# A change to a kernel

A Trainium2 kernel in raw Bass. Each change is traced through the code before it is run; then its result is given, and at the end why.

## The inputs

The reference program's inputs, by name, type and shape:

~~~text
x: float32 [2, 256, 128]
ctx_1024: float32 [2, 512, 128]
L0_attn_sink_bias: float32 []
L0_attn_Wq: float32 [128, 128]
L0_attn_bq: float32 [128]
L0_attn_Wk: float32 [32, 128]
L0_attn_bk: float32 [32]
L0_attn_Wv: float32 [32, 128]
L0_attn_bv: float32 [32]
L0_attn_Wo: float32 [128, 128]
L0_attn_bo: float32 [128]
L0_xattn_Wq: float32 [128, 128]
L0_xattn_Wk: float32 [128, 128]
L0_xattn_Wv: float32 [128, 128]
L0_xattn_Wo: float32 [128, 128]
L0_ffn_router_weight: float32 [8, 128]
L0_ffn_router_bias: float32 [8]
L0_ffn_gate_up_proj: float32 [8, 128, 512]
L0_ffn_gate_up_bias: float32 [8, 512]
L0_ffn_down_proj: float32 [8, 256, 128]
L0_ffn_down_bias: float32 [8, 128]
~~~

## The kernel

This version passes the check below. Parts that the changes do not touch are left out, as marked.

~~~python
import numpy as np
import concourse.bass as bass
from concourse import mybir
from contextlib import ExitStack
P = 128
B, S, D = 2, 256, 128
T = B * S
NT = T // P
SK = 512
NKT = SK // P
H1, KV, HD1, WIN = 8, 2, 16, 32
H2, HD2 = 16, 8
NE, FI = 8, 256
NC = FI // P
TERMS = 6
SLOTS = 8
NPARTS = 3
NPAIR = H2 // 2
QUADS = 4
UNITS = B * QUADS
STEPS = 4 * UNITS
LAG2 = 8
LAGV = 2
RING = 4
LAST = STEPS + LAG2 + LAGV + 1
NX = B * NE
AHEAD = 4
FFN_FROM = STEPS
EPS = 1e-5
ONES2 = float(np.uint32(0x3F803F80).view(np.float32))
MASKED = -1e30
STRIP = (P, P + WIN)
HB = (4, 3)
VC = 2 * HD1
Q_PARTS = (0, 0, 0, 1, 1, 2)
K_PARTS = (0, 1, 2, 0, 1, 0)
PACK1 = dict(ident=P, wq=P, wk=P, wv=P, bq=1, bk=1, sink=1, head=H1, wo=P, bv=P, bo=D)
PACK2 = dict(wq=P, wk=P, wv=P, wo=P, wr=NE, br=NE, gub=4 * NE, iota=NE)
def columns(pack):
    at, out = 0, {}
    for name, n in pack.items():
        out[name] = (at, at + n)
        at += n
    return out, at
def build(nc, x, ctxT, pack1, pack2, maskc, gu, dn, db, out):
    fp32, bf16, u32 = mybir.dt.float32, mybir.dt.bfloat16, mybir.dt.uint32
    ALU, ACT, AX = mybir.AluOpType, mybir.ActivationFunctionType, mybir.AxisListType
    c1, n1 = columns(PACK1)
    c2, n2 = columns(PACK2)
    with ExitStack() as ctx:
        def sb(name, shape, dt=fp32):
            return ctx.enter_context(nc.sbuf_tensor(name, shape, dt))
        def sem(name):
            return ctx.enter_context(nc.semaphore(name))
        xs = sb("xs", [P, NT, D])
        xbo = sb("xbo", [P, NT, D])
        w1 = sb("w1", [P, n1])
        w2 = sb("w2", [P, n2])
        msk = sb("msk", [P, 4 * P + 3 * STRIP[1] + P], bf16)
        ctx_sb = sb("ctx_sb", [P, B * SK])
        db_sb = sb("db_sb", [NE, D])
        stats = sb("stats", [P, 3, NT, 6])
        mv = sb("mv", [P, 3, NT, 2])
        veps = sb("veps", [P, 3, NT])
        mhalf = sb("mhalf", [P, NT])
        rstd = sb("rstd", [P, 3, NT])
        xn = sb("xn", [P, 3, NT, D])
        xnT = sb("xnT", [P, 3, T])
        qT = sb("qT", [P, T])
        kT = sb("kT", [P, T])
        vpad = sb("vpad", [P, NT, H1, VC])
        vspill = sb("vspill", [WIN, B, H1, VC])
        negm1 = sb("negm1", [P, NT, H1])
        rmax1 = sb("rmax1", [P, NT, H1])
# ... lines 75 to 81 left out
        x1 = sb("x1", [P, NT, D])
# ... lines 83 to 100 left out
        x2 = sb("x2", [P, NT, D])
# ... lines 102 to 126 left out
        wcol = lambda name: w1[:, c1[name][0]:c1[name][1]]
        xcol = lambda name: w2[:, c2[name][0]:c2[name][1]]
        identf = wcol("ident")
        mask_at = (msk[:, 0:4 * P], msk[:, 4 * P:4 * P + 3 * STRIP[1]])
        identb = msk[:, 4 * P + 3 * STRIP[1]:]
        ps = ctx.enter_context(nc.psum_tensor("ps", [P, 8, 512], fp32))
        psb = lambda b: ps[:, b, :]
        d_x, d_w1, d_msk, d_ctx, d_w2, d_gu, d_dn = (sem(n) for n in
                                                     ("d_x", "d_w1", "d_msk", "d_ctx", "d_w2", "d_gu", "d_dn"))
# ... lines 136 to 140 left out
        ones_ready = sem("ones_ready")
        vzeroed = sem("vzeroed")
        chain = sem("chain")
        pchain = sem("pchain")
        kmid_ready = sem("kmid_ready")
        var_ready, rstd_ready, xn_ready, xbo_ready = sem("var_ready"), sem("rstd_ready"), sem("xn_ready"), sem("xbo_ready")
        xnT_ps, xnT_ready = sem("xnT_ps"), sem("xnT_ready")
        kv2_ps = sem("kv2_ps")
        khi_ready, kres_ready, kparts_ready, vaug_ready = (sem("khi_ready"), sem("kres_ready"), sem("kparts_ready"), sem("vaug_ready"))
        qkv1_ps = sem("qkv1_ps")
        qT_ready, kT_ready, kexp_ready, vpad_ready = sem("qT_ready"), sem("kT_ready"), sem("kexp_ready"), sem("vpad_ready")
        s1_ps, negm1_ready, p1_ready, esink_ready, pn1_ready = (sem("s1_ps"), sem("negm1_ready"), sem("p1_ready"), sem("esink_ready"), sem("pn1_ready"))
        spill_ready = sem("spill_ready")
        pT1_ps, pT1a_ready, pT1b_ready = sem("pT1_ps"), sem("pT1a_ready"), sem("pT1b_ready")
        q2_ps, qhi_ready, qres_ready, qparts_ready = sem("q2_ps"), sem("qhi_ready"), sem("qres_ready"), sem("qparts_ready")
        s2_ps, m2_ready = sem("s2_ps"), sem("m2_ready")
        gu3_ready, th_ready, u3_ready, bup_ready = sem("gu3_ready"), sem("th_ready"), sem("u3_ready"), sem("bup_ready")
        nmq_ready = sem("nmq_ready")
        m7_full, m7_read = sem("m7_full"), sem("m7_read")
# ... lines 160 to 166 left out
        turned_at = lambda g: (g - LAG2 - LAGV - 4) // 4 if g >= LAG2 + LAGV + 4 and (g - LAG2 - LAGV) % 4 == 0 else None
        def uses_at(g):
            out = [("o1", 3), ("y1", 3)] if g == 3 else []
            if g % 4 == 1 and 4 <= g < STEPS + 4:
                out.append(("maxima", g // 4 - 1))
            if turned_at(g) is not None:
                out.append(("outputs", turned_at(g)))
            return out + [u for at, u in ((5, ("xn2", 1)), (6, ("q2", 1)), (27, ("o2T", 0)), (28, ("y2", 0)), (31, ("xn3", 0)),
                                          (32, ("router", 0)), (35, ("cwT", 0)), (36, ("bias", 0))) if at == g]
        chunk_at = {**{FFN_FROM + n: n for n in range(NC * AHEAD)}, **{40:8,41:9,43:10}}
        CHUNKS_IN_STEPS = len(chunk_at)
        LATE = {11: ("o2T", 1), 12: ("y2", 1), 15: ("xn3", 1), 18: ("router", 1), 22: ("cwT", 1), 24: ("bias", 1)}
        Y2_CHUNK, ROUTER_CHUNK = (n for n in sorted(LATE) if LATE[n][0] in ("y2", "router"))
        USES = [("q1", 0), ("o1", 0), ("y1", 0), ("o1", 1), ("y1", 1), ("xn2", 0), ("q2", 0), ("o1", 2), ("y1", 2)] + [u for g in range(LAST + 1) for u in uses_at(g)] + [LATE[n] for n in sorted(LATE)]
        use = {u: k for k, u in enumerate(USES)}
        heads_of_bank = lambda k: [(i, min(i + HB[k], H1)) for i in range(0, H1, HB[k])]
        s1_bank = lambda t: (0, 2, 0, 4)[t]
        s2_bank = lambda g: 2 - 2 * (g % 2)
        M7 = 7
        unit = lambda u: (u // QUADS, u % QUADS)
        @block.sync
        def _(sp):
            sp.dma_start(xs[:, :, :], x.rearrange("(t p) d -> p t d", p=P)).then_inc(d_x, 16)
            sp.dma_start(w1[:, :], pack1).then_inc(d_w1, 16)
            sp.dma_start(msk[:, :], maskc).then_inc(d_msk, 16)
            sp.dma_start(gu_sb[:, :, :], gu.rearrange("e p n -> p e n")).then_inc(d_gu, 16)
            sp.dma_start(dn_sb[:, :, :, :], dn.rearrange("e (c p) d -> p e c d", p=P)).then_inc(d_dn, 16)
            sp.dma_start(db_sb[:, :], db).then_inc(d_dn, 16)
            sp.wait_ge(khi_ready, 2)
            sp.wait_ge(kmid_ready, 1)
            sp.wait_ge(kparts_ready, 4)
            sp.wait_ge(ones_ready, 1)
            for pair in range(NPAIR):
                sp.dma_start(kst[:, pair, :], kparts[2 * pair * HD2:2 * (pair + 1) * HD2, :, :]).then_inc(d_kst[pair // 2], 16)
            def stack_queries(b, pairs):
                sp.wait_ge(qparts_ready, 2 * (b + 1))
                sp.wait_ge(m7_read, use["q2", b] + 1)
                sp.wait_ge(ones_ready, 2)
                sp.wait_ge(zeroed, 4)
                for pair in pairs:
                    for s in range(2):
                        h = 2 * pair + s
                        sp.dma_start(qst[64 * s:64 * (s + 1), pair, b, s, :],
                                     qparts[h * HD2:(h + 1) * HD2, :, b * S:(b + 1) * S]).then_inc(d_qst[b * NPAIR + pair], 16)
            def stack_maxima(u):
                b, quad = unit(u)
                sp.wait_ge(m7_read, use["maxima", u] + 1)
                for s in range(2):
                    sp.dma_start(qst[64 * s + TERMS:64 * (s + 1):SLOTS, 2 * quad:2 * quad + 2, b, s, :],
                                 nmp[2 * HD2 * s:2 * HD2 * (s + 1), u % 2, :]).then_inc(d_nm[u], 16)
            stack_queries(0, range(NPAIR))
            stack_maxima(0)
            stack_maxima(1)
            stack_queries(1, range(0, 4))
            stack_maxima(2)
            stack_queries(1, range(4, NPAIR))
            for u in range(3, UNITS):
                stack_maxima(u)
            for b in range(B):
                sp.wait_ge(acc_ready, 2 * (b + 1))
                sp.dma_start(out[b * S:(b + 1) * S, :].rearrange("(t p) d -> p t d", p=P), acc[:, 2 * b:2 * b + 2, :]).then_inc(d_out, 16)
            sp.wait_ge(d_out, 16 * B)
        def split_max(pool, u):
            b, quad = unit(u)
            m = m2[:, 2 * b:2 * b + 2, 4 * quad:4 * quad + 4].rearrange("p i (g s) -> p i s g", s=2)
            k = u % 2
            pool.wait_ge(m2_ready, 4 * (u + 1))
            if u == 0:
                pool.wait_ge(ones_ready, 3)
            if u >= 2:
                pool.wait_ge(m7_full, use["maxima", u - 2] + 1)
            nc.gpsimd.tensor_scalar(nmf[:, :, :, :], m, -1.0, None, ALU.mult).then_inc(pchain, 1)
            pool.wait_ge(pchain, 4 * u + 1)
            nc.gpsimd.tensor_copy(nmq[:, k, :, :, 0, :], nmf[:, :, :, :]).then_inc(pchain, 1)
            pool.wait_ge(pchain, 4 * u + 2)
            nc.gpsimd.tensor_tensor(nmr[:, :, :, :], nmf[:, :, :, :], nmq[:, k, :, :, 0, :], ALU.subtract).then_inc(pchain, 1)
            pool.wait_ge(pchain, 4 * u + 3)
            nc.gpsimd.tensor_copy(nmq[:, k, :, :, 1, :], nmr[:, :, :, :]).then_inc(pchain, 1)
            pool.wait_ge(pchain, 4 * u + 4)
            nc.gpsimd.tensor_tensor(nmq[:, k, :, :, 2, :], nmr[:, :, :, :], nmq[:, k, :, :, 1, :], ALU.subtract).then_inc(nmq_ready, 1)
        def gate_times_up(pool, n):
            pool.wait_ge(g1_ready, n + 1)
            pool.wait_ge(u3_ready, n + 1)
            if n >= 2:
                pool.wait_ge(act_ready, n - 1)
            nc.gpsimd.tensor_tensor(gu3[:, n % 2, :], g1[:, n % 2, :], u3[:, n % 2, :], ALU.mult).then_inc(gu3_ready, 1)
        @block.gpsimd
        def _(pool):
            nc.gpsimd.memset(mhalf[:, :], -0.5).then_inc(zeroed, 1)
            nc.gpsimd.memset(vaug[:, :, :, :], 0.0).then_inc(zeroed, 1)
            pool.wait_ge(var_ready, 1)
            pool.wait_ge(zeroed, 2)
            nc.gpsimd.tensor_tensor(rstd[:, 0, :], veps[:, 0, :], mhalf[:, :], ALU.pow).then_inc(rstd_ready, 1)
            nc.gpsimd.memset(vaug[:, :, :, HD2:HD2 + 1], 1.0).then_inc(zeroed, 1)
            nc.gpsimd.memset(kparts[:, TERMS:SLOTS, :].rearrange("p a b -> p (a b)").bitcast(fp32), ONES2).then_inc(ones_ready, 1)
            nc.gpsimd.memset(qparts[:, TERMS:SLOTS, :].rearrange("p a b -> p (a b)").bitcast(fp32), 0.0).then_inc(ones_ready, 1)
            nc.gpsimd.memset(nmq[:, :, :, :, :, :].rearrange("p a b c d e -> p (a b c d e)").bitcast(fp32), 0.0).then_inc(ones_ready, 1)
            nc.gpsimd.memset(qst[:, :, :, :, :].rearrange("p a b c d -> p (a b c d)").bitcast(fp32), 0.0).then_inc(zeroed, 1)
            pool.wait_ge(d_x, 16)
            pool.wait_ge(d_w1, 16)
            nc.gpsimd.tensor_tensor(xbo[:, :, :], xs[:, :, :], wcol("bo").unsqueeze(1).to_broadcast([P, NT, D]), ALU.add).then_inc(xbo_ready, 1)
            pool.wait_ge(kres_ready, 1)
            nc.gpsimd.tensor_copy(kparts[:, 1, :], kres[:, :]).then_inc(kmid_ready, 1)
            nc.gpsimd.tensor_copy(kparts[:, 4, :], kres[:, :]).then_inc(kparts_ready, 1)
            pool.wait_ge(kmid_ready, 1)
            nc.gpsimd.tensor_tensor(kparts[:, 2, :], kres[:, :], kparts[:, 1, :], ALU.subtract).then_inc(kparts_ready, 1)
            pool.wait_ge(d_w2, 16)
            nc.gpsimd.tensor_scalar(bup[:, :], xcol("gub"), 1.0, None, ALU.add).then_inc(bup_ready, 1)
            for k, (n, b) in enumerate(((1, 0), (1, 1), (2, 0), (2, 1))):
                if k == 1:
                    split_max(pool, 0)
                if k == 2:
                    for u in range(1, UNITS - 1):
                        split_max(pool, u)
                if k == 3:
                    split_max(pool, UNITS - 1)
                    for chunk in range(Y2_CHUNK):
                        gate_times_up(pool, chunk)
                pool.wait_ge(var_ready, 2 + k)
                nc.gpsimd.tensor_tensor(rstd[:, n, 2 * b:2 * b + 2], veps[:, n, 2 * b:2 * b + 2], mhalf[:, 0:2], ALU.pow).then_inc(rstd_ready, 1)
            for n in range(Y2_CHUNK, NX * NC):
                gate_times_up(pool, n)
        @block.scalar
        def _(act):
            act.dma_start(ctx_sb[:, :], ctxT).then_inc(d_ctx, 16)
            act.dma_start(w2[:, :], pack2).then_inc(d_w2, 16)
            act.wait_ge(xnT_ps, 1)
            nc.scalar.activation(xnT[:, 0, :], psb(6), ACT.Copy).then_inc(xnT_ready, 1)
            act.wait_ge(qkv1_ps, 1)
            nc.scalar.activation(kT[:, :], psb(0), ACT.Identity, bias=wcol("bk")).then_inc(kT_ready, 1)
            def context_keys():
                act.wait_ge(kv2_ps, 1)
                for c in range(2):
                    nc.scalar.activation(kparts[:, 0, c * 512:(c + 1) * 512], psb(5 + c), ACT.Copy).then_inc(khi_ready, 1)
            def context_values():
                act.wait_ge(khi_ready, 2)
                for j, term in enumerate((3, 5)):
                    nc.scalar.activation(kparts[:, term, :], kparts[:, 0, :], ACT.Copy).then_inc(kparts_ready, 1)
                act.wait_ge(kv2_ps, 2)
                act.wait_ge(zeroed, 3)
                for c in range(2):
                    nc.scalar.activation(vaug[:, 4 * c:4 * c + 4, :, 0:HD2],
                                         psb(5 + c).rearrange("p (t h d) -> p t h d", t=4, d=HD2), ACT.Copy).then_inc(vaug_ready, 1)
            def softmax1(t):
                k = t % 2
                act.wait_ge(negm1_ready, t + 1)
                for i, (h0, h1) in enumerate(heads_of_bank(k)):
                    for h in range(h0, h1):
                        src = ps[:, s1_bank(t) + i, (h - h0) * STRIP[k]:(h - h0 + 1) * STRIP[k]]
                        if t >= 2 and h == 0:
                            act.wait_ge(pn1_ready, t - 1)
                        nc.scalar.activation(p1[:, k, h, 0:STRIP[k]], src, ACT.Exp, bias=negm1[:, t, h:h + 1],
                                             accum_out=sums1[:, t, h:h + 1]).then_inc(p1_ready, 1)
                nc.scalar.activation(esink[:, t, :], negm1[:, t, :], ACT.Exp, bias=wcol("sink")).then_inc(esink_ready, 1)
            def pT1_half(t):
                act.wait_ge(pT1_ps, t + 1)
                if t >= 2:
                    act.wait_ge(m7_full, use["o1", t - 2] + 1)
                nc.scalar.activation(pT1[:, t % 2, 0:4, :], psb(s1_bank(t)).rearrange("p (h q) -> p h q", h=4), ACT.Copy).then_inc(pT1a_ready, 1)
            def turn1(t):
                act.wait_ge(m7_full, use["o1", t] + 1)
                nc.scalar.activation(oT1[:, t % 2, :], ps[:, M7, 0:P], ACT.Copy).then_inc(m7_read, 1)
            def single(kind, b):
                k = use[kind, b]
                cols = slice(b * S, (b + 1) * S)
                if kind in ("xn2", "o2T", "xn3"):
                    dst = {"xn2": xnT[:, 1, cols], "o2T": o2T[:, cols], "xn3": xnT[:, 2, cols]}[kind]
                    act.wait_ge(m7_full, k + 1)
                    nc.scalar.activation(dst, ps[:, M7, 0:S], ACT.Copy).then_inc(m7_read, 1)
                if kind == "q2":
                    act.wait_ge(m7_full, k + 1)
                    nc.scalar.activation(qparts[:, 0:3, cols], ps[:, M7, 0:S].unsqueeze(1).to_broadcast([P, 3, S]), ACT.Copy).then_inc(qhi_ready, 1)
                if kind == "router":
                    act.wait_ge(lg_ready, b + 1)
                    nc.scalar.activation(ex[:, 2 * b:2 * b + 2, :], lg[:, 2 * b:2 * b + 2, :], ACT.Exp).then_inc(ex_ready, 1)
            softmax1(0)
# ... lines 343 to 355 left out
            def exponentials(g):
                if g >= RING:
                    act.wait_ge(pv_step, g - RING + 1)
                for pair in range(2):
                    n = 2 * g + pair
                    act.wait_ge(st_ps, n + 1)
                    nc.scalar.activation(pT2[:, g % RING, 2 * pair:2 * pair + 2, :],
                                         psb(4 + n % 2).rearrange("p (s q) -> p s q", s=2), ACT.Exp,
                                         scale=float(HD2) ** -0.5).then_inc(p2_ready, 1)
            def out_quad(u):
                act.wait_ge(pv_step, 4 * u + 4)
                if u >= 2:
                    act.wait_ge(m7_full, use["outputs", u - 2] + 1)
                nc.scalar.activation(oq[:, u % 2, :], ps[:, 6, 0:S], ACT.Copy).then_inc(oq_ready, 1)
            def max_rows(u):
                act.wait_ge(m7_full, use["maxima", u] + 1)
                if u >= 2:
                    act.wait_ge(d_nm[u - 2], 16 * 2)
                nc.scalar.activation(nmp[:, u % 2, :], ps[0:4 * HD2, M7, 0:S], ACT.Copy).then_inc(m7_read, 1)
            def expert_half(n):
                bias_u = bup[:, 4 * (n // NC % NE) + NC + n % NC:4 * (n // NC % NE) + NC + n % NC + 1]
                act.wait_ge(u_ps, n + 1)
                if n == 0:
                    act.wait_ge(bup_ready, 1)
                if n >= 2:
                    act.wait_ge(u3_ready, n - 1)
                nc.scalar.activation(u1[:, n % 2, :], ps[:, 2 + n % 2, 0:S], ACT.Identity, bias=bias_u).then_inc(u1_ready, 1)
                act.wait_ge(g1_ready, n + 1)
                if n >= 2:
                    act.wait_ge(act_ready, n - 1)
                nc.scalar.activation(th[:, n % 2, :], g1[:, n % 2, :], ACT.Tanh, scale=0.5 * 1.702).then_inc(th_ready, 1)
            for g in range(LAST + 1):
# ... lines 388 to 408 left out
        def _(dve):
            links = [0]
            def link(ins):
                links[0] += 1
                ins.then_inc(chain, 1)
                dve.wait_ge(chain, links[0])
            def moments(n, src, tiles):
                for t in tiles:
                    links[0] += 1
                    nc.vector.bn_stats(stats[:, n, t, :], src[:, t, :]).then_inc(chain, 1)
                dve.wait_ge(chain, links[0])
                for t in tiles:
                    last = nc.vector.bn_aggr(mv[:, n, t, :], stats[:, n, t, :])
                link(last)
                tt = slice(tiles[0], tiles[-1] + 1)
                nc.vector.tensor_scalar(veps[:, n, tt], mv[:, n, tt, 1], EPS, None, ALU.add).then_inc(var_ready, 1)
            def normalise(n, src, tiles, k):
                dve.wait_ge(rstd_ready, k)
                for t in tiles:
                    nc.vector.tensor_scalar(xn[:, n, t, :], src[:, t, :], mv[:, n, t, 0:1], rstd[:, n, t:t + 1],
                                            ALU.subtract, ALU.mult).then_inc(xn_ready, 1)
            tiles_of = lambda b: range(2 * b, 2 * b + 2)
            nc.vector.memset(vpad[:, :, :, :], 0.0).then_inc(vzeroed, 1)
            nc.vector.memset(vspill[:, :, :, :], 0.0).then_inc(vzeroed, 1)
            dve.wait_ge(d_x, 16)
            moments(0, xs, range(NT))
            normalise(0, xs, range(NT), 1)
            dve.wait_ge(d_w1, 16)
            dve.wait_ge(m7_full, use["q1", 0] + 1)
            nc.vector.tensor_scalar(qT[:, :], psb(M7), wcol("bq"), float(HD1) ** -0.5, ALU.add, ALU.mult).then_inc(m7_read, 1)
            dve.wait_ge(kT_ready, 1)
            def spread_keys(b):
                cols = slice(b * S, (b + 1) * S)
                for h in range(H1):
                    nc.vector.tensor_scalar(kexp[:, h, cols], kT[:, cols], w1[:, c1["head"][0] + h:c1["head"][0] + h + 1], None, ALU.mult).then_inc(kexp_ready, 1)
            by_pair = lambda v: v.rearrange("p h c -> p (h c)").rearrange("p (g k d) -> p g k d", k=4, d=HD1)[:, :, 0:4:3, :]
            rows = lambda v: v.rearrange("p (g r d) -> p g r d", r=2, d=HD1)
            spread_keys(0)
            dve.wait_ge(qkv1_ps, 2)
            dve.wait_ge(vzeroed, 2)
            for b in range(B):
                nc.vector.tensor_tensor(by_pair(vspill[:, b, :, :]), rows(ps[0:WIN, 2, b * P:(b + 1) * P]), rows(wcol("bv")[0:WIN]), ALU.add).then_inc(vpad_ready, 1)
            for t in range(NT):
                nc.vector.tensor_tensor(by_pair(vpad[:, t, :, :]), rows(ps[:, 5, t * P:(t + 1) * P]), rows(wcol("bv")), ALU.add).then_inc(vpad_ready, 1)
            def context_keys():
                dve.wait_ge(khi_ready, 2)
                link(nc.vector.tensor_tensor(kres[:, 0:512], psb(5), kparts[:, 0, 0:512], ALU.subtract))
                nc.vector.tensor_tensor(kres[:, 512:1024], psb(6), kparts[:, 0, 512:1024], ALU.subtract).then_inc(kres_ready, 1)
            def maxima1(t):
                k = t % 2
                dve.wait_ge(s1_ps, t + 1)
                if k == 0:
                    link(nc.vector.tensor_reduce(rmax1[:, t, :], ps[:, s1_bank(t):s1_bank(t) + 2, :].rearrange("p b (h j) -> p (b h) j", h=4), AX.X, ALU.max))
                else:
                    a = s1_bank(t)
                    nc.vector.tensor_reduce(rmax1[:, t, 0:6].rearrange("p (b h) -> p b h", b=2),
                                            ps[:, a:a + 2, 0:3 * STRIP[1]].rearrange("p b (h j) -> p b h j", h=3), AX.X, ALU.max)
                    link(nc.vector.tensor_reduce(rmax1[:, t, 6:8], ps[:, a + 2, 0:2 * STRIP[1]].rearrange("p (h j) -> p h j", h=2), AX.X, ALU.max))
                nc.vector.tensor_scalar(negm1[:, t, :], rmax1[:, t, :], wcol("sink"), -1.0, ALU.max, ALU.mult).then_inc(negm1_ready, 1)
            def normalise_p(t):
                k = t % 2
                dve.wait_ge(p1_ready, H1 * (t + 1))
                dve.wait_ge(esink_ready, t + 1)
                link(nc.vector.tensor_tensor(den1[:, t, :], sums1[:, t, :], esink[:, t, :], ALU.add))
                link(nc.vector.reciprocal(rden1[:, t, :], den1[:, t, :]))
                if t >= 2:
                    dve.wait_ge(pT1_ps, t - 1)
                nc.vector.tensor_tensor(pn1[:, k, :, 0:STRIP[k]], p1[:, k, :, 0:STRIP[k]],
                                        rden1[:, t, :].unsqueeze(2).to_broadcast([P, H1, STRIP[k]]), ALU.mult).then_inc(pn1_ready, 1)
                if k == 1:
                    dve.wait_ge(pn1_ready, t + 1)
                    if t == 3:
                        dve.wait_ge(m7_full, use["o1", 1] + 1)
                    nc.vector.transpose(pTs[:, :, :], pn1[0:WIN, 1, :, 0:WIN]).then_inc(spill_ready, 1)
            def pT1_half(t):
                dve.wait_ge(pT1_ps, t + 1)
                if t >= 2:
                    dve.wait_ge(m7_full, use["o1", t - 2] + 1)
                nc.vector.tensor_copy(pT1[:, t % 2, 4:8, :], psb(s1_bank(t) + 1).rearrange("p (h q) -> p h q", h=4)).then_inc(pT1b_ready, 1)
            def residual1(t):
                dve.wait_ge(m7_full, use["y1", t] + 1)
                dve.wait_ge(xbo_ready, 1)
                nc.vector.tensor_tensor(x1[:, t, :], ps[:, M7, P:2 * P], xbo[:, t, :], ALU.add).then_inc(m7_read, 1)
            def single(kind, b):
                k = use[kind, b]
                cols = slice(b * S, (b + 1) * S)
                tt = slice(2 * b, 2 * b + 2)
                if kind == "q2":
                    dve.wait_ge(qhi_ready, b + 1)
                    link(nc.vector.tensor_tensor(qres[:, cols], ps[:, M7, 0:S], qparts[:, 0, cols], ALU.subtract))
                    nc.vector.tensor_copy(qparts[:, 3, cols], qres[:, cols]).then_inc(qparts_ready, 1)
                    nc.vector.tensor_copy(qparts[:, 4, cols], qres[:, cols]).then_inc(qparts_ready, 1)
                    dve.wait_ge(qparts_ready, 2 * b + 1)
                    nc.vector.tensor_tensor(qparts[:, 5, cols], qres[:, cols], qparts[:, 3, cols], ALU.subtract).then_inc(m7_read, 1)
                if kind == "y2":
                    dve.wait_ge(m7_full, k + 1)
                    nc.vector.tensor_tensor(x2[:, tt, :], ps[:, M7, 0:S].rearrange("p (t d) -> p t d", t=2), x1[:, tt, :], ALU.add).then_inc(m7_read, 1)
                    dve.wait_ge(m7_read, k + 1)
                    moments(2, x2, tiles_of(b))
                if kind == "router":
                    dve.wait_ge(m7_full, k + 1)
                    br = xcol("br").unsqueeze(1).to_broadcast([P, 2, NE])
                    nc.vector.tensor_tensor(lg[:, tt, :], ps[:, M7, 0:2 * NE].rearrange("p (t e) -> p t e", e=NE), br, ALU.add).then_inc(m7_read, 1)
                    dve.wait_ge(m7_read, k + 1)
                    link(nc.vector.tensor_reduce(lmax[:, tt], lg[:, tt, :], AX.X, ALU.max))
                    nc.vector.tensor_tensor(lg[:, tt, :], lg[:, tt, :], lmax[:, tt].unsqueeze(2).to_broadcast([P, 2, NE]), ALU.subtract).then_inc(lg_ready, 1)
                if kind == "cwT":
                    dve.wait_ge(m7_full, k + 1)
                    nc.vector.tensor_copy(cwT[:, cols], ps[0:NE, M7, 0:S]).then_inc(m7_read, 1)
                if kind == "bias":
                    dve.wait_ge(m7_full, k + 1)
                    nc.vector.tensor_tensor(acc[:, tt, :], ps[:, M7, 0:S].rearrange("p (t d) -> p t d", t=2), x2[:, tt, :], ALU.add).then_inc(m7_read, 1)
            def top_two(b):
                tt = slice(2 * b, 2 * b + 2)
                dve.wait_ge(ex_ready, b + 1)
                link(nc.vector.tensor_reduce(esum[:, tt], ex[:, tt, :], AX.X, ALU.add))
                link(nc.vector.reciprocal(rsum[:, tt], esum[:, tt]))
                link(nc.vector.tensor_tensor(sc[:, tt, :], ex[:, tt, :], rsum[:, tt].unsqueeze(2).to_broadcast([P, 2, NE]), ALU.mult))
                for t in tiles_of(b):
                    last = nc.vector.max(top[:, t, :], sc[:, t, :])
                link(last)
                for t in tiles_of(b):
                    last = nc.vector.max_index(topi[:, t, :], top[:, t, :], sc[:, t, :])
                link(last)
                link(nc.vector.tensor_copy(topf[:, tt, :], topi[:, tt, :]))
                iota = xcol("iota").unsqueeze(1).to_broadcast([P, 2, NE])
                for k in range(2):
                    last = nc.vector.tensor_tensor(hit[:, k, tt, :], iota, topf[:, tt, k:k + 1].to_broadcast([P, 2, NE]), ALU.is_equal)
                link(last)
                for k in range(2):
                    last = nc.vector.tensor_tensor(hw[:, k, tt, :], hit[:, k, tt, :], top[:, tt, k:k + 1].to_broadcast([P, 2, NE]), ALU.mult)
                link(last)
                nc.vector.tensor_tensor(cw[:, tt, :], hw[:, 0, tt, :], hw[:, 1, tt, :], ALU.add).then_inc(cw_ready, 1)
                dve.wait_ge(cw_ready, b + 1)
                link(nc.vector.tensor_scalar(cwh[:, tt, :], cw[:, tt, :], 0.5, None, ALU.mult))
            maxima1(0)
            spread_keys(1)
            maxima1(1)
            context_keys()
            normalise_p(0)
            pT1_half(0)
            normalise_p(1)
            residual1(0)
            pT1_half(1)
            residual1(1)
            dve.wait_ge(m7_read, use["y1", 1] + 1)
            moments(1, x1, tiles_of(0))
            normalise(1, x1, tiles_of(0), 2)
            maxima1(2)
            single("q2", 0)
            def head_outputs(u):
                b, quad = unit(u)
                dve.wait_ge(m7_full, use["outputs", u] + 1)
                o = ps[:, M7, 0:S].rearrange("p (i k c) -> p i k c", i=2, c=32)
                link(nc.vector.reciprocal(rs2[:, 2 * b:2 * b + 2, 4 * quad:4 * quad + 4], o[:, :, :, HD2]))
                nc.vector.tensor_tensor(o2[:, 2 * b:2 * b + 2, 32 * quad:32 * quad + 32].rearrange("p i (k d) -> p i k d", d=HD2),
                                        o[:, :, :, 0:HD2],
                                        rs2[:, 2 * b:2 * b + 2, 4 * quad:4 * quad + 4].unsqueeze(3).to_broadcast([P, 2, 4, HD2]),
                                        ALU.mult).then_inc(m7_read, 1)
            def expert_half(n):
                bias_g = w2[:, c2["gub"][0] + 4 * (n // NC % NE) + n % NC:c2["gub"][0] + 4 * (n // NC % NE) + n % NC + 1]
                dve.wait_ge(g_ps, n + 1)
                nc.vector.tensor_scalar(g1[:, n % 2, :], ps[:, n % 2, 0:S], bias_g, 7.0, ALU.add, ALU.min).then_inc(g1_ready, 1)
                dve.wait_ge(u1_ready, n + 1)
                nc.vector.tensor_scalar(u3[:, n % 2, :], u1[:, n % 2, :], -6.0, 8.0, ALU.max, ALU.min).then_inc(u3_ready, 1)
                if n >= 1:
                    activate(n - 1)
            def expert_chunk(n):
                expert_half(n)
                if n % NC == NC - 1 and n // NC >= AHEAD:
                    combine(n // NC - AHEAD)
            def activate(n):
                m, c = n // NC, n % NC
                dve.wait_ge(gu3_ready, n + 1)
                dve.wait_ge(th_ready, n + 1)
                if m >= AHEAD and c == 0:
                    dve.wait_ge(dn_ps, m - AHEAD + 1)
                nc.vector.scalar_tensor_tensor(act_sb[:, m % AHEAD, c, :], th[:, n % 2, :], 1.0, gu3[:, n % 2, :], ALU.add, ALU.mult).then_inc(act_ready, 1)
            def combine(m):
                b, e = m // NE, m % NE
                dve.wait_ge(dn_ps, m + 1)
                if e == 0:
                    dve.wait_ge(m7_read, use["bias", b] + 1)
                else:
                    dve.wait_ge(dn_used, 2 * (m - b))
                for t in tiles_of(b):
                    nc.vector.scalar_tensor_tensor(acc[:, t, :], ps[:, 4 + m % 2, (t % 2) * D:(t % 2 + 1) * D], cwh[:, t, e:e + 1], acc[:, t, :],
                                                   ALU.mult, ALU.add).then_inc(acc_ready if e == NE - 1 else dn_used, 1)
            def row_maxima(g):
                b, quad = unit(g // 4)
                qt, pair = 2 * b + g % 4 // 2, 2 * quad + g % 2
                dve.wait_ge(s2_ps, g + 1)
                nc.vector.tensor_reduce(m2[:, qt, 2 * pair:2 * pair + 2], ps[:, s2_bank(g):s2_bank(g) + 2, :], AX.X, ALU.max).then_inc(m2_ready, 1)
# ... lines 602 to 607 left out
            for g in range(LAST + 1):
                if g < STEPS:
                    if g >= 1:
                        row_maxima(g)
                if g == 2:
                    pT1_half(3)
                if g == 3:
                    residual1(3)
                    dve.wait_ge(m7_read, use["y1", 3] + 1)
                    moments(1, x1, tiles_of(1))
                if g == 4:
                    normalise(1, x1, tiles_of(1), 3)
                for kind, k in uses_at(g):
                    if kind == "outputs":
                        head_outputs(k)
                    elif kind not in ("o1", "y1", "maxima"):
                        single(kind, k)
                if g == 29:
                    normalise(2, x2, tiles_of(0), 4)
                if g == 33:
                    top_two(0)
                if g in chunk_at:
                    expert_chunk(chunk_at[g])
            for n in range(CHUNKS_IN_STEPS, NX * NC):
                if n in LATE:
                    single(*LATE[n])
                expert_chunk(n)
                if n == Y2_CHUNK:
                    normalise(2, x2, tiles_of(1), 5)
                if n == ROUTER_CHUNK:
                    top_two(1)
            activate(NX * NC - 1)
            for m in range(NX - AHEAD, NX):
                combine(m)
        @block.tensor
        def _(pe):
            mm = nc.tensor.matmul
            pe.wait_ge(d_w1, 16)
            for t in range(NT):
                pe.wait_ge(xn_ready, t + 1)
                last = nc.tensor.transpose(ps[:, 6, t * P:(t + 1) * P], xn[:, 0, t, :], identf)
            last.then_inc(xnT_ps, 1)
            pe.wait_ge(xnT_ready, 1)
            mm(psb(M7), wcol("wq"), xnT[:, 0, :], start=True, stop=True).then_inc(m7_full, 1)
            mm(psb(0), wcol("wk"), xnT[:, 0, :], start=True, stop=True).then_inc(qkv1_ps, 1)
            for t in range(NT):
                mm(ps[:, 5, t * P:(t + 1) * P], xnT[:, 0, t * P:(t + 1) * P], wcol("wv"), start=True, stop=True)
            for b in range(B):
                k0 = b * S + P - WIN
                last = mm(ps[0:WIN, 2, b * P:(b + 1) * P], xnT[:, 0, k0:k0 + WIN], wcol("wv"), start=True, stop=True)
            last.then_inc(qkv1_ps, 1)
            def context_keys():
                pe.wait_ge(d_ctx, 16)
                pe.wait_ge(d_w2, 16)
                pe.wait_ge(vpad_ready, B + NT)
                for c in range(2):
                    last = mm(psb(5 + c), xcol("wk"), ctx_sb[:, c * 512:(c + 1) * 512], start=True, stop=True)
                last.then_inc(kv2_ps, 1)
            def context_values():
                pe.wait_ge(kres_ready, 1)
                for k in range(B * NKT):
                    last = mm(ps[:, 5 + k // 4, (k % 4) * P:(k % 4 + 1) * P], ctx_sb[:, k * P:(k + 1) * P], xcol("wv"), start=True, stop=True)
                last.then_inc(kv2_ps, 1)
            def strip_scores(t):
                k, a = t % 2, s1_bank(t)
                key0 = (t // 2) * S + (P - WIN if k else 0)
                if t == 2:
                    pe.wait_ge(pT1a_ready, 1)
                    pe.wait_ge(pT1b_ready, 1)
                if t == 3:
                    pe.wait_ge(p1_ready, 2 * H1)
                    pe.wait_ge(vaug_ready, 2)
                for i, (h0, h1) in enumerate(heads_of_bank(k)):
                    n = (h1 - h0) * STRIP[k]
                    mm(ps[:, a + i, 0:n], identb, mask_at[k][:, 0:n], start=True, stop=False)
                    last = mm(ps[:, a + i, 0:n].rearrange("p (h j) -> p h j", h=h1 - h0), qT[:, t * P:(t + 1) * P],
                              kexp[:, h0:h1, key0:key0 + STRIP[k]], start=False, stop=True)
                last.then_inc(s1_ps, 1)
            def strip_transposes(t):
                k, a = t % 2, s1_bank(t)
                pe.wait_ge(pn1_ready, t + 1)
                for h in range(H1):
                    last = nc.tensor.transpose(ps[:, a + h // 4, (h % 4) * P:(h % 4 + 1) * P], pn1[:, k, h, STRIP[k] - P:STRIP[k]], identf)
                last.then_inc(pT1_ps, 1)
            def strip_output(t):
                k = t % 2
                pe.wait_ge(pT1a_ready, t + 1)
                pe.wait_ge(pT1b_ready, t + 1)
                pe.wait_ge(m7_read, use["o1", t])
                if k == 1:
                    pe.wait_ge(spill_ready, t // 2 + 1)
                for odd in range(2):
                    for r in range(0, P, VC):
                        h = 2 * (r // VC) + odd
                        last = mm(ps[r:r + VC, M7, 0:P], vpad[:, t, h, :], pT1[:, k, h, :], start=not odd, stop=bool(odd) and k == 0)
                if k == 1:
                    for odd in range(2):
                        for r in range(0, P, VC):
                            h = 2 * (r // VC) + odd
                            last = mm(ps[r:r + VC, M7, 0:WIN], vspill[:, t // 2, h, :], pTs[:, h, :], start=False, stop=bool(odd))
                last.then_inc(m7_full, 1)
                pe.wait_ge(m7_read, use["y1", t])
                mm(ps[:, M7, P:2 * P], oT1[:, k, :], wcol("wo"), start=True, stop=True).then_inc(m7_full, 1)
            def single(kind, b):
                k = use[kind, b]
                pe.wait_ge(m7_read, k)
                two = range(2)
                at = lambda j: ps[:, M7, j * P:(j + 1) * P]
                if kind == "xn2":
                    pe.wait_ge(xn_ready, NT + 2 * b + 2)
                    last = [nc.tensor.transpose(at(j), xn[:, 1, 2 * b + j, :], identf) for j in two][-1]
                if kind == "q2":
                    last = mm(ps[:, M7, 0:S], xcol("wq"), xnT[:, 1, b * S:(b + 1) * S], start=True, stop=True)
                if kind == "maxima":
                    pe.wait_ge(nmq_ready, b + 1)
                    last = [mm(ps[0:4 * HD2, M7, j * P:(j + 1) * P], nmq[:, b % 2, j, :, :, :].rearrange("p s j g -> p (s j g)"), identb,
                               start=True, stop=True) for j in two][-1]
                if kind == "outputs":
                    pe.wait_ge(oq_ready, b + 1)
                    last = [nc.tensor.transpose(at(j), oq[:, b % 2, j * P:(j + 1) * P], identf) for j in two][-1]
                if kind == "o2T":
                    last = [nc.tensor.transpose(at(j), o2[:, 2 * b + j, :], identf) for j in two][-1]
                if kind == "y2":
                    last = [mm(at(j), o2T[:, (2 * b + j) * P:(2 * b + j + 1) * P], xcol("wo"), start=True, stop=True) for j in two][-1]
                if kind == "xn3":
                    pe.wait_ge(xn_ready, 2 * NT + 2 * b + 2)
                    last = [nc.tensor.transpose(at(j), xn[:, 2, 2 * b + j, :], identf) for j in two][-1]
                if kind == "router":
                    last = [mm(ps[:, M7, j * NE:(j + 1) * NE], xnT[:, 2, (2 * b + j) * P:(2 * b + j + 1) * P], xcol("wr"), start=True, stop=True) for j in two][-1]
                if kind == "cwT":
                    pe.wait_ge(cw_ready, b + 1)
                    last = [nc.tensor.transpose(ps[0:NE, M7, j * P:(j + 1) * P], cw[:, 2 * b + j, :], identf) for j in two][-1]
                if kind == "bias":
                    pe.wait_ge(d_dn, 32)
                    last = [mm(at(j), cwT[:, (2 * b + j) * P:(2 * b + j + 1) * P], db_sb[:, :], start=True, stop=True) for j in two][-1]
                last.then_inc(m7_full, 1)
            pe.wait_ge(d_msk, 16)
            pe.wait_ge(m7_read, use["q1", 0] + 1)
            pe.wait_ge(kexp_ready, H1)
            strip_scores(0)
            pe.wait_ge(vpad_ready, B)
            strip_scores(1)
            context_keys()
            strip_transposes(0)
            strip_output(0)
            context_values()
            strip_transposes(1)
            strip_output(1)
            pe.wait_ge(kexp_ready, B * H1)
            strip_scores(2)
            single("xn2", 0)
            single("q2", 0)
            strip_scores(3)
            def row_scores(g):
                b, quad = unit(g // 4)
# ... lines 763 to 775 left out
            def key_scores(g):
                b, quad = unit(g // 4)
                k0 = b * SK + g % 4 * P
                for pair in range(2):
# ... lines 780 to 785 left out
                    mm(psb(4 + n % 2), kst[:, 2 * quad + pair, k0:k0 + P], qst[:, 2 * quad + pair, b, :, :],
                       start=True, stop=True).then_inc(st_ps, 1)
            def weighted_values(g):
                b, quad = unit(g // 4)
                step = g % 4
                if step == 0:
                    if g >= 4:
                        pe.wait_ge(oq_ready, g // 4)
                pe.wait_ge(p2_ready, 2 * g + 2)
                for k in range(4):
                    last = mm(ps[32 * k:32 * k + 32, 6, 0:S], vaug[:, b * NKT + step, 4 * quad + k, :], pT2[:, g % RING, k, :],
                              start=(step == 0), stop=(step == NKT - 1))
                last.then_inc(pv_step, 1)
            def up(n):
                m, c = n // NC, n % NC
                b, e = m // NE, m % NE
                if n % (NC * NE) == 0:
                    pe.wait_ge(m7_read, use["xn3", b] + 1)
                if n >= 2:
                    pe.wait_ge(g1_ready, n - 1)
                else:
                    pe.wait_ge(m2_ready, STEPS)
                mm(ps[:, n % 2, 0:S], gu_sb[:, e, c * P:(c + 1) * P], xnT[:, 2, b * S:(b + 1) * S], start=True, stop=True).then_inc(g_ps, 1)
                if n >= 2:
                    pe.wait_ge(u1_ready, n - 1)
# ... lines 811 to 827 left out
            def chunk(n):
                if n % NC == 0 and n // NC >= AHEAD:
                    down(n // NC - AHEAD)
                up(n)
# ... lines 832 to 863 left out
def kernel(**inputs):
# ... lines 865 to 869 left out
    rows = lambda v: np.broadcast_to(v.reshape(1, -1), (P, v.size))
# ... lines 871 to 883 left out
    masks = [np.tile(np.where(ok, 0.0, MASKED), (1, n)) for ok, n in ((first, HB[0]), (second, HB[1]))]
# ... lines 885 to 891 left out
    args = [nc.dram_tensor(k, v.shape, mybir.dt.from_np(v.dtype), kind="ExternalInput").ap() for k, v in arrays.items()]
    out = nc.dram_tensor("out", (T, D), mybir.dt.float32, kind="ExternalOutput").ap()
# ... lines 894 to 897 left out
~~~

## The check

Each version is built for the chip and then run in the instruction-level simulator with its race detector on. The run must end, and the outputs must be finite and agree with the reference within bounds. A version can fail by a data race, a semaphore race, a deadlock, NaN or inf, wrong values, a read of memory that it has not written, or a refusal by the build. The simulator fills memory that was never written with NaN and refuses most reads of bytes that still belong to an earlier tile.

## Change 1, to the kernel above

~~~diff
--- before.py
+++ after.py
@@ -62,7 +62,7 @@
         stats = sb("stats", [P, 3, NT, 6])
         mv = sb("mv", [P, 3, NT, 2])
         veps = sb("veps", [P, 3, NT])
-        mhalf = sb("mhalf", [P, NT])
+        mhalf = sb("mhalf", [P, 2])
         rstd = sb("rstd", [P, 3, NT])
         xn = sb("xn", [P, 3, NT, D])
         xnT = sb("xnT", [P, 3, T])
@@ -147,7 +147,7 @@
         xnT_ps, xnT_ready = sem("xnT_ps"), sem("xnT_ready")
         kv2_ps = sem("kv2_ps")
         khi_ready, kres_ready, kparts_ready, vaug_ready = (sem("khi_ready"), sem("kres_ready"), sem("kparts_ready"), sem("vaug_ready"))
-        qkv1_ps = sem("qkv1_ps")
+        kv1_ps = sem("kv1_ps")
         qT_ready, kT_ready, kexp_ready, vpad_ready = sem("qT_ready"), sem("kT_ready"), sem("kexp_ready"), sem("vpad_ready")
         s1_ps, negm1_ready, p1_ready, esink_ready, pn1_ready = (sem("s1_ps"), sem("negm1_ready"), sem("p1_ready"), sem("esink_ready"), sem("pn1_ready"))
         spill_ready = sem("spill_ready")
@@ -177,11 +177,12 @@
         CHUNKS_IN_STEPS = len(chunk_at)
         LATE = {11: ("o2T", 1), 12: ("y2", 1), 15: ("xn3", 1), 18: ("router", 1), 22: ("cwT", 1), 24: ("bias", 1)}
         Y2_CHUNK, ROUTER_CHUNK = (n for n in sorted(LATE) if LATE[n][0] in ("y2", "router"))
-        USES = [("q1", 0), ("o1", 0), ("y1", 0), ("o1", 1), ("y1", 1), ("xn2", 0), ("q2", 0), ("o1", 2), ("y1", 2)] + [u for g in range(LAST + 1) for u in uses_at(g)] + [LATE[n] for n in sorted(LATE)]
+        USES = [("q1", 0), ("o1", 0), ("y1", 0), ("q1", 1), ("v1", 1), ("o1", 1), ("y1", 1), ("xn2", 0), ("q2", 0), ("o1", 2), ("y1", 2)] + [u for g in range(LAST + 1) for u in uses_at(g)] + [LATE[n] for n in sorted(LATE)]
         use = {u: k for k, u in enumerate(USES)}
         heads_of_bank = lambda k: [(i, min(i + HB[k], H1)) for i in range(0, H1, HB[k])]
         s1_bank = lambda t: (0, 2, 0, 4)[t]
         s2_bank = lambda g: 2 - 2 * (g % 2)
+        XNT_BANK, K_BANK = (6, 3), (4, 2)
         M7 = 7
         unit = lambda u: (u // QUADS, u % QUADS)
         @block.sync
@@ -254,9 +255,10 @@
         def _(pool):
             nc.gpsimd.memset(mhalf[:, :], -0.5).then_inc(zeroed, 1)
             nc.gpsimd.memset(vaug[:, :, :, :], 0.0).then_inc(zeroed, 1)
-            pool.wait_ge(var_ready, 1)
             pool.wait_ge(zeroed, 2)
-            nc.gpsimd.tensor_tensor(rstd[:, 0, :], veps[:, 0, :], mhalf[:, :], ALU.pow).then_inc(rstd_ready, 1)
+            for b in range(B):
+                pool.wait_ge(var_ready, b + 1)
+                nc.gpsimd.tensor_tensor(rstd[:, 0, 2 * b:2 * b + 2], veps[:, 0, 2 * b:2 * b + 2], mhalf[:, 0:2], ALU.pow).then_inc(rstd_ready, 1)
             nc.gpsimd.memset(vaug[:, :, :, HD2:HD2 + 1], 1.0).then_inc(zeroed, 1)
             nc.gpsimd.memset(kparts[:, TERMS:SLOTS, :].rearrange("p a b -> p (a b)").bitcast(fp32), ONES2).then_inc(ones_ready, 1)
             nc.gpsimd.memset(qparts[:, TERMS:SLOTS, :].rearrange("p a b -> p (a b)").bitcast(fp32), 0.0).then_inc(ones_ready, 1)
@@ -282,7 +284,7 @@
                     split_max(pool, UNITS - 1)
                     for chunk in range(Y2_CHUNK):
                         gate_times_up(pool, chunk)
-                pool.wait_ge(var_ready, 2 + k)
+                pool.wait_ge(var_ready, B + 1 + k)
                 nc.gpsimd.tensor_tensor(rstd[:, n, 2 * b:2 * b + 2], veps[:, n, 2 * b:2 * b + 2], mhalf[:, 0:2], ALU.pow).then_inc(rstd_ready, 1)
             for n in range(Y2_CHUNK, NX * NC):
                 gate_times_up(pool, n)
@@ -290,10 +292,12 @@
         def _(act):
             act.dma_start(ctx_sb[:, :], ctxT).then_inc(d_ctx, 16)
             act.dma_start(w2[:, :], pack2).then_inc(d_w2, 16)
-            act.wait_ge(xnT_ps, 1)
-            nc.scalar.activation(xnT[:, 0, :], psb(6), ACT.Copy).then_inc(xnT_ready, 1)
-            act.wait_ge(qkv1_ps, 1)
-            nc.scalar.activation(kT[:, :], psb(0), ACT.Identity, bias=wcol("bk")).then_inc(kT_ready, 1)
+            for b in range(B):
+                act.wait_ge(xnT_ps, b + 1)
+                nc.scalar.activation(xnT[:, 0, b * S:(b + 1) * S], ps[:, XNT_BANK[b], 0:S], ACT.Copy).then_inc(xnT_ready, 1)
+            for b in range(B):
+                act.wait_ge(kv1_ps, 2 * b + 1)
+                nc.scalar.activation(kT[:, b * S:(b + 1) * S], ps[:, K_BANK[b], 0:S], ACT.Identity, bias=wcol("bk")).then_inc(kT_ready, 1)
             def context_keys():
                 act.wait_ge(kv2_ps, 1)
                 for c in range(2):
@@ -431,25 +435,32 @@
             nc.vector.memset(vpad[:, :, :, :], 0.0).then_inc(vzeroed, 1)
             nc.vector.memset(vspill[:, :, :, :], 0.0).then_inc(vzeroed, 1)
             dve.wait_ge(d_x, 16)
-            moments(0, xs, range(NT))
-            normalise(0, xs, range(NT), 1)
-            dve.wait_ge(d_w1, 16)
-            dve.wait_ge(m7_full, use["q1", 0] + 1)
-            nc.vector.tensor_scalar(qT[:, :], psb(M7), wcol("bq"), float(HD1) ** -0.5, ALU.add, ALU.mult).then_inc(m7_read, 1)
-            dve.wait_ge(kT_ready, 1)
+            for b in range(B):
+                moments(0, xs, tiles_of(b))
+            for b in range(B):
+                normalise(0, xs, tiles_of(b), b + 1)
+            def queries1(b):
+                cols = slice(b * S, (b + 1) * S)
+                dve.wait_ge(m7_full, use["q1", b] + 1)
+                nc.vector.tensor_scalar(qT[:, cols], ps[:, M7, 0:S], wcol("bq"), float(HD1) ** -0.5, ALU.add, ALU.mult).then_inc(m7_read, 1)
             def spread_keys(b):
                 cols = slice(b * S, (b + 1) * S)
+                dve.wait_ge(kT_ready, b + 1)
                 for h in range(H1):
                     nc.vector.tensor_scalar(kexp[:, h, cols], kT[:, cols], w1[:, c1["head"][0] + h:c1["head"][0] + h + 1], None, ALU.mult).then_inc(kexp_ready, 1)
             by_pair = lambda v: v.rearrange("p h c -> p (h c)").rearrange("p (g k d) -> p g k d", k=4, d=HD1)[:, :, 0:4:3, :]
             rows = lambda v: v.rearrange("p (g r d) -> p g r d", r=2, d=HD1)
+            def spread_values(b, bank):
+                nc.vector.tensor_tensor(by_pair(vspill[:, b, :, :]), rows(ps[0:WIN, bank, 2 * P:3 * P]), rows(wcol("bv")[0:WIN]), ALU.add).then_inc(vpad_ready, 1)
+                for j in range(2):
+                    last = nc.vector.tensor_tensor(by_pair(vpad[:, 2 * b + j, :, :]), rows(ps[:, bank, j * P:(j + 1) * P]), rows(wcol("bv")), ALU.add)
+                    last.then_inc(vpad_ready if j == 0 or bank != M7 else m7_read, 1)
+            dve.wait_ge(d_w1, 16)
+            queries1(0)
             spread_keys(0)
-            dve.wait_ge(qkv1_ps, 2)
+            dve.wait_ge(kv1_ps, 2)
             dve.wait_ge(vzeroed, 2)
-            for b in range(B):
-                nc.vector.tensor_tensor(by_pair(vspill[:, b, :, :]), rows(ps[0:WIN, 2, b * P:(b + 1) * P]), rows(wcol("bv")[0:WIN]), ALU.add).then_inc(vpad_ready, 1)
-            for t in range(NT):
-                nc.vector.tensor_tensor(by_pair(vpad[:, t, :, :]), rows(ps[:, 5, t * P:(t + 1) * P]), rows(wcol("bv")), ALU.add).then_inc(vpad_ready, 1)
+            spread_values(0, 5)
             def context_keys():
                 dve.wait_ge(khi_ready, 2)
                 link(nc.vector.tensor_tensor(kres[:, 0:512], psb(5), kparts[:, 0, 0:512], ALU.subtract))
@@ -549,11 +560,14 @@
             pT1_half(0)
             normalise_p(1)
             residual1(0)
+            queries1(1)
+            dve.wait_ge(m7_full, use["v1", 1] + 1)
+            spread_values(1, M7)
             pT1_half(1)
             residual1(1)
             dve.wait_ge(m7_read, use["y1", 1] + 1)
             moments(1, x1, tiles_of(0))
-            normalise(1, x1, tiles_of(0), 2)
+            normalise(1, x1, tiles_of(0), 3)
             maxima1(2)
             single("q2", 0)
             def head_outputs(u):
@@ -616,14 +630,14 @@
                     dve.wait_ge(m7_read, use["y1", 3] + 1)
                     moments(1, x1, tiles_of(1))
                 if g == 4:
-                    normalise(1, x1, tiles_of(1), 3)
+                    normalise(1, x1, tiles_of(1), 4)
                 for kind, k in uses_at(g):
                     if kind == "outputs":
                         head_outputs(k)
                     elif kind not in ("o1", "y1", "maxima"):
                         single(kind, k)
                 if g == 29:
-                    normalise(2, x2, tiles_of(0), 4)
+                    normalise(2, x2, tiles_of(0), 5)
                 if g == 33:
                     top_two(0)
                 if g in chunk_at:
@@ -633,7 +647,7 @@
                     single(*LATE[n])
                 expert_chunk(n)
                 if n == Y2_CHUNK:
-                    normalise(2, x2, tiles_of(1), 5)
+                    normalise(2, x2, tiles_of(1), 6)
                 if n == ROUTER_CHUNK:
                     top_two(1)
             activate(NX * NC - 1)
@@ -642,24 +656,33 @@
         @block.tensor
         def _(pe):
             mm = nc.tensor.matmul
+            cols = lambda b: slice(b * S, (b + 1) * S)
+            def queries1(b):
+                pe.wait_ge(m7_read, use["q1", b])
+                mm(ps[:, M7, 0:S], wcol("wq"), xnT[:, 0, cols(b)], start=True, stop=True).then_inc(m7_full, 1)
+            def keys1(b):
+                pe.wait_ge(xnT_ready, b + 1)
+                mm(ps[:, K_BANK[b], 0:S], wcol("wk"), xnT[:, 0, cols(b)], start=True, stop=True).then_inc(kv1_ps, 1)
+            def values1(b, bank):
+                for j in range(2):
+                    t = 2 * b + j
+                    mm(ps[:, bank, j * P:(j + 1) * P], xnT[:, 0, t * P:(t + 1) * P], wcol("wv"), start=True, stop=True)
+                k0 = b * S + P - WIN
+                return mm(ps[0:WIN, bank, 2 * P:3 * P], xnT[:, 0, k0:k0 + WIN], wcol("wv"), start=True, stop=True)
             pe.wait_ge(d_w1, 16)
-            for t in range(NT):
-                pe.wait_ge(xn_ready, t + 1)
-                last = nc.tensor.transpose(ps[:, 6, t * P:(t + 1) * P], xn[:, 0, t, :], identf)
-            last.then_inc(xnT_ps, 1)
-            pe.wait_ge(xnT_ready, 1)
-            mm(psb(M7), wcol("wq"), xnT[:, 0, :], start=True, stop=True).then_inc(m7_full, 1)
-            mm(psb(0), wcol("wk"), xnT[:, 0, :], start=True, stop=True).then_inc(qkv1_ps, 1)
-            for t in range(NT):
-                mm(ps[:, 5, t * P:(t + 1) * P], xnT[:, 0, t * P:(t + 1) * P], wcol("wv"), start=True, stop=True)
             for b in range(B):
-                k0 = b * S + P - WIN
-                last = mm(ps[0:WIN, 2, b * P:(b + 1) * P], xnT[:, 0, k0:k0 + WIN], wcol("wv"), start=True, stop=True)
-            last.then_inc(qkv1_ps, 1)
+                for t in range(2 * b, 2 * b + 2):
+                    pe.wait_ge(xn_ready, t + 1)
+                    last = nc.tensor.transpose(ps[:, XNT_BANK[b], t % 2 * P:(t % 2 + 1) * P], xn[:, 0, t, :], identf)
+                last.then_inc(xnT_ps, 1)
+            keys1(0)
+            queries1(0)
+            values1(0, 5).then_inc(kv1_ps, 1)
+            keys1(1)
             def context_keys():
                 pe.wait_ge(d_ctx, 16)
                 pe.wait_ge(d_w2, 16)
-                pe.wait_ge(vpad_ready, B + NT)
+                pe.wait_ge(vpad_ready, 3)
                 for c in range(2):
                     last = mm(psb(5 + c), xcol("wk"), ctx_sb[:, c * 512:(c + 1) * 512], start=True, stop=True)
                 last.then_inc(kv2_ps, 1)
@@ -745,11 +768,14 @@
             pe.wait_ge(m7_read, use["q1", 0] + 1)
             pe.wait_ge(kexp_ready, H1)
             strip_scores(0)
-            pe.wait_ge(vpad_ready, B)
+            pe.wait_ge(kT_ready, B)
             strip_scores(1)
             context_keys()
             strip_transposes(0)
             strip_output(0)
+            queries1(1)
+            pe.wait_ge(m7_read, use["v1", 1])
+            values1(1, M7).then_inc(m7_full, 1)
             context_values()
             strip_transposes(1)
             strip_output(1)
~~~

### Trace

1. The hunks in order.
- `mhalf` shrinks to [P, 2].
- Semaphore `qkv1_ps` becomes `kv1_ps`.
- `USES` gains `("q1", 1)` and `("v1", 1)` after `("y1", 0)`. `XNT_BANK = (6, 3)` and `K_BANK = (4, 2)` are new.
- Pool: `rstd` of norm 0 in two halves; later waits become `B + 1 + k`.
- Scalar: `xnT` and `kT` are copied per batch from the new banks.
- Vector: moments, normalise, `queries1`, `spread_keys` and `spread_values` per batch; batch 1's queries and values move after `residual1(0)`; `normalise` counts become 3 to 6.
- Tensor: transposes, `keys1`, `queries1`, `values1` per batch; `context_keys` waits `vpad_ready` 3; `strip_scores(1)` is preceded by `kT_ready` B; batch 1's queries and values use bank 7 after `strip_output(0)`.

2. `mhalf` is memset whole, and every printed use is `mhalf[:, 0:2]`. The increments on `zeroed` stay 1 (mhalf), 2 (vaug), 3, 4, and `wait_ge(zeroed, 2)` still precedes the first pow. Closed.

3. Counts of `var_ready`: `moments(0, xs, tiles_of(b))` gives 1 and 2. Pool waits 1, then 2, and each pow reads only its own two columns of `veps`. Later trips wait 3, 4, 5, 6, matching (1,0), (1,1), (2,0), (2,1). `rstd_ready` reaches 1, 2, then 3 to 6, and the vector side asks `b + 1`, 3, 4, 5, 6. `tiles_of` is defined above its first use. In `moments`, bn_stats and bn_aggr are both fenced by `chain` before the `veps` operation. `normalise` reads `mv` only after that fence.

4. Front transposes: trip b=0 waits `xn_ready` 1, 2 and writes bank 6 columns 0 to 255; b=1 waits 3, 4 and writes bank 3. Scalar waits `xnT_ps` 1 and reads bank 6, then 2 and reads bank 3. Could a bank conflict arise while Scalar reads bank 3? The matrix engine is then in `keys1(0)` (bank 4), `queries1(0)` (bank 7) or `values1(0, 5)` (bank 5); all differ. `keys1(1)` waits `xnT_ready` 2 before touching bank 2. Each `xnT` half is read after its own count.

5. `kv1_ps` rises by `keys1(0)` to 1, `values1(0, 5)` to 2, `keys1(1)` to 3, all on one engine; the Trainium skill states that matmuls complete in program order. Scalar waits 1 and 3 (`2 * b + 1`), Vector waits 2. Each value names the right matmul, including the three of bank 5. Bias `wcol("bk")` is behind the `d_w1` wait that the matrix engine passed before `keys1`. `queries1(0)` waits `m7_read` 0, which is vacuous, and bank 7 is then unused.

6. Reuse of banks. `strip_scores(0)` takes banks 0 and 1, not used by the new front end. `strip_scores(1)` takes banks 2, 3, 4 (3, 3, 2 heads). Who still reads them? Scalar reads 3 for `xnT`, 4 and 2 for `kT`. `pe.wait_ge(kT_ready, B)` needs both `kT` copies, and the bank 3 copy was already required by `xnT_ready` 2. `context_keys` writes 5 and 6: bank 6 was read before `xnT_ready` 1; bank 5 needs `spread_values(0, 5)`, whose three operations all increment `vpad_ready` (bank is not M7, so j=1 does as well). The count is exactly 3, and the wait is for 3. The old 6 covered both batches, so 3 is no short count.

7. Bank 7 indices: q1,0=0; o1,0=1; y1,0=2; q1,1=3; v1,1=4; o1,1=5; y1,1=6; xn2,0=7; q2,0=8. Matrix side: `strip_output(0)` raises `m7_full` to 3; `queries1(1)` waits `m7_read` 3 and raises it to 4; `values1(1, M7)` waits `m7_read` 4 and raises it to 5; `strip_output(1)` waits `m7_read` 5. Vector side: `residual1(0)` makes `m7_read` 3; `queries1(1)` waits `m7_full` 4 and makes 4; the next wait is 5, and `spread_values(1, M7)` does vspill (vpad_ready), j=0 (vpad_ready), j=1 (m7_read to 5). Does 5 cover the first two reads? They are earlier on Vector, which the Trainium skill calls a strict FIFO, and the signalling instruction is the last of the three. The printed `last`/`link` pattern in `moments` rests on the same order. Scalar's `turn1(1)` then waits `m7_full` 6. Later uses go by `use[...]`, so they shift together.

8. Accumulation in bank 7: each `values1` matmul is a complete start/stop group at disjoint columns, so clearing bits harms no open sum. `strip_output(1)` opens afresh with `start=not odd` in each 32-row strip.

9. Data consumers. Strips 0 and 1 read `qT` columns 0 to 255, ready at `m7_read` 1, and `kexp` batch 0, ready at 8. Strips 2 and 3 read columns 256 to 511, written before `m7_read` 4, which the matrix engine already waited for; `kexp_ready` 16 covers `spread_keys(1)`, which waits `kT_ready` 2. `strip_output(0)` reads `vpad` tile 0 after `vpad_ready` 3; tiles 2, 3 and `vspill` batch 1 are finished at `m7_read` 5. The vpad memsets precede all writes through `vzeroed` 2. The late writes touch slices that strips 0 and 1 do not read.

10. Cycles. The matrix engine now holds `context_values` until Vector passes `queries1(1)`, which stands after `normalise_p(1)` and `residual1(0)`. `normalise_p(1)` needs Scalar's `softmax1(1)`; `residual1(0)` needs `turn1(0)`. Would Scalar's `context_values` (waits `kv2_ps` 2) come ahead of either? For `turn1(0)` the old order already forbade that, since `strip_output(0)` precedes `context_values` on the matrix engine. For `softmax1(1)` the order lies in lines 343 to 355, which are left out. Vector's printed order places `normalise_p(1)` before `residual1(0)`, which suits an early `softmax1(1)` but does not prove it. Past that point, `pT1_half(1)` needs `strip_transposes(1)`, which needs only `pn1_ready` 2, already given. No printed cycle.

11. Legality: the new Vector operations each have one PSUM tensor and SBUF operands; writes go to SBUF. Matmul outputs are at most 256 columns in one bank. No printed line still names `qkv1_ps`.

12. Weighing: no fault found in the printed lines. The riskiest new access is batch 1's values in bank 7, closed by j=1 incrementing `m7_read` to 5 and `pe.wait_ge(m7_read, use["o1", t])`. What remains is a possible hang through Scalar's unseen order. The forecast is a pass.

Verdict before the run: it passes the check (chance of passing: 86 in 100).

### Result

The version passed the check.

## Why change 1 passed

A near version failed with a data race:

~~~text
PsumBankConflict: PSUM bank conflict (core 0): Activation READ(ps) and the earlier PE WRITE(ps) both use PSUM bank 6, partitions 0-31, and nothing orders them: the earlier instruction is PE instruction #4 and engine Activation is only synchronized with PE instructions through #2.
Prior Instruction I-1553 :  PE Matmult wait:S[xn_ready]>=4 out=[dt.float32@ps_set+3456:[[4096, 128], [1, 128]]] in=[dt.float32@w1_set:[[907, 128], [1, 128]], dt.float32@xn_set+384:[[1536, 128], [1, 128]]] start_tensor_calc=True stop_tensor_calc=True is_transpose=True tile_size=(128, 128) tile_position=(0, 0)  update:S[xnT_ps]++1
[cut]
~~~

From that version to this one:

~~~diff
--- before.py
+++ after.py
@@ -183,4 +183,5 @@
         s1_bank = lambda t: (0, 2, 0, 4)[t]
         s2_bank = lambda g: 2 - 2 * (g % 2)
+        XNT_BANK, K_BANK = (6, 3), (4, 2)
         M7 = 7
         unit = lambda u: (u // QUADS, u % QUADS)
@@ -294,8 +295,8 @@
             for b in range(B):
                 act.wait_ge(xnT_ps, b + 1)
-                nc.scalar.activation(xnT[:, 0, b * S:(b + 1) * S], ps[:, 6, b * S:(b + 1) * S], ACT.Copy).then_inc(xnT_ready, 1)
+                nc.scalar.activation(xnT[:, 0, b * S:(b + 1) * S], ps[:, XNT_BANK[b], 0:S], ACT.Copy).then_inc(xnT_ready, 1)
             for b in range(B):
                 act.wait_ge(kv1_ps, 2 * b + 1)
-                nc.scalar.activation(kT[:, b * S:(b + 1) * S], ps[:, 4, b * S:(b + 1) * S], ACT.Identity, bias=wcol("bk")).then_inc(kT_ready, 1)
+                nc.scalar.activation(kT[:, b * S:(b + 1) * S], ps[:, K_BANK[b], 0:S], ACT.Identity, bias=wcol("bk")).then_inc(kT_ready, 1)
             def context_keys():
                 act.wait_ge(kv2_ps, 1)
@@ -662,5 +663,5 @@
             def keys1(b):
                 pe.wait_ge(xnT_ready, b + 1)
-                mm(ps[:, 4, cols(b)], wcol("wk"), xnT[:, 0, cols(b)], start=True, stop=True).then_inc(kv1_ps, 1)
+                mm(ps[:, K_BANK[b], 0:S], wcol("wk"), xnT[:, 0, cols(b)], start=True, stop=True).then_inc(kv1_ps, 1)
             def values1(b, bank):
                 for j in range(2):
@@ -673,5 +674,5 @@
                 for t in range(2 * b, 2 * b + 2):
                     pe.wait_ge(xn_ready, t + 1)
-                    last = nc.tensor.transpose(ps[:, 6, t * P:(t + 1) * P], xn[:, 0, t, :], identf)
+                    last = nc.tensor.transpose(ps[:, XNT_BANK[b], t % 2 * P:(t % 2 + 1) * P], xn[:, 0, t, :], identf)
                 last.then_inc(xnT_ps, 1)
             keys1(0)
~~~

The easiest place to break is the per-batch front end. Scalar copies batch 0 of `xnT` after `act.wait_ge(xnT_ps, b + 1)` with b=0, while the matrix engine may already be transposing batch 1. `XNT_BANK, K_BANK = (6, 3), (4, 2)` keeps this right: Scalar reads bank 6 while batch 1 is written to bank 3.

The near version put both batches in bank 6, in disjoint columns. Its message names the pair: an Activation read of `ps` against PE instruction #4, with Activation synchronized only through #2. The offset 3456 is 6*512+384, so #4 is the t=3 transpose, which waits `xn_ready` 4. The wait `xnT_ps` 1 covers only t=0 and t=1.

The rule comes from the message and from the Trainium skill's PSUM page: two engines must be ordered by bank and 32-partition quadrant, so different columns do not help. In the earlier passing kernel a single `xnT_ps` increment after all four transposes protected bank 6.

`K_BANK` removes the same overlap for keys: `keys1(1)` waits only `xnT_ready` 2, which does not order it after Scalar's batch 0 `kT` read (that key conflict was not run). Reuse of banks 2 to 4 by `strip_scores(1)` is closed by `pe.wait_ge(kT_ready, B)`, and bank 7 by the `m7_read` counts 3, 4 and 5.

The trace in hindsight. The forecast was right. Step 4 decided the near fault's place: bank 6 is read while batch 1 goes to bank 3. It asked aloud only about the bank 3 read, though its listed banks also cover the bank 6 read. Step 6 covered the reuse of banks 2, 3 and 4, and step 7 the bank 7 sequence; their counts recompute correctly. 

Step 7 leaned on Vector's strict FIFO for completion of earlier reads; the Trainium skill gives FIFO queues but warns that a Vector instruction that is not held may start earlier. Step 10 left `softmax1(1)` open because lines 343 to 355 are left out. The pass settles that doubt for the simulator: no hang occurred. It settles nothing about the chip.

To carry over. When one PSUM copy is split into per-batch copies, check that the next batch's matrix writes use a different bank, or wait for the earlier copy: disjoint columns of one bank still conflict.
